# Layer-0 aggregation: the split between counted and gathered edge groups, and the schedule of gathered bodies beside the counted pairs on the Vector, Scalar and Tensor engines

A Trainium2 kernel in raw Bass, reviewed for correctness before it was run.

## The reference

~~~python
import numpy as np
import jax
import jax.numpy as jnp
def _softmax(x, axis=-1):
    return jax.nn.softmax(x, axis=axis)
def _gelu(x):
    return jax.nn.gelu(x, approximate=True)
def _silu(x):
    return jax.nn.silu(x)
def _sigmoid(x):
    return jax.nn.sigmoid(x)
def _layernorm(x, axis=-1, eps=1e-05):
    m = jnp.mean(x, axis=axis, keepdims=True)
    v = jnp.var(x, axis=axis, keepdims=True)
    return (x - m) / jnp.sqrt(v + eps)
def _scatter_add(tgt, idx, src, axis=0):
    return tgt.at[idx].add(src)
def _segment_sum(src, seg, n):
    return jax.ops.segment_sum(src, seg, n)
kernel_name = 'mk_gnn_resnorm_d2_gnn_r8_6657ee'
def setup_inputs(seed: int=0):
    np.random.seed(seed)
    _w = jnp.asarray
    def _rec_inputs():
        import jax
        import jax.numpy as jnp
        _gk = jax.random.key(seed)
        x = -0.000202 + 1 * jax.random.normal(jax.random.fold_in(_gk, 1), (6250, 128), jnp.float32)
        _s = jax.random.randint(jax.random.fold_in(_gk, 2), (100000,), 0, 6250, jnp.int32)
        _d = jax.random.randint(jax.random.fold_in(_gk, 3), (100000,), 0, 6250, jnp.int32)
        _loop = jnp.arange(6250, dtype=jnp.int32)
        src = jnp.concatenate([_s, _d, _loop])
        dst = jnp.concatenate([_d, _s, _loop])
        _o = jnp.argsort(dst, stable=True)
        src = src[_o]
        dst = dst[_o]
        edge_type_9 = jax.random.randint(jax.random.fold_in(_gk, 13), (206250,), 0, 9, jnp.int32)
        return (x, src, dst, edge_type_9)
    x, src, dst, edge_type_9 = _rec_inputs()
    def _L0_gnn_setup():
        import jax, jax.numpy as jnp
        import numpy as np
        NUM_EDGE_TYPES = 8
        HIDDEN = 128
        N_NODES = 6250
        N_EDGES = 75000
        def _gru_cell(x, h, W_ih, W_hh, b_ih, b_hh):
            H = h.shape[-1]
            gi = x @ W_ih.T + b_ih
            gh = h @ W_hh.T + b_hh
            i_r, i_z, i_n = (gi[:, :H], gi[:, H:2 * H], gi[:, 2 * H:])
            h_r, h_z, h_n = (gh[:, :H], gh[:, H:2 * H], gh[:, 2 * H:])
            r = jax.nn.sigmoid(i_r + h_r)
            z = jax.nn.sigmoid(i_z + h_z)
            n = jnp.tanh(i_n + r * h_n)
            return (1.0 - z) * n + z * h
        key = jax.random.key(seed)
        ks = jax.random.split(key, 10)
        H = HIDDEN
        h = jax.random.normal(ks[0], (N_NODES, H), dtype=jnp.float32)
        edge_index = jax.random.randint(ks[1], (2, N_EDGES), 0, N_NODES, dtype=jnp.int32)
        edge_type = jax.random.randint(ks[2], (N_EDGES,), 0, NUM_EDGE_TYPES + 1, dtype=jnp.int32)
        s = 1.0 / np.sqrt(H)
        W_msg = jax.random.uniform(ks[3], (H, H), jnp.float32, -s, s)
        b_msg = jax.random.uniform(ks[4], (H,), jnp.float32, -s, s)
        edge_embed = jax.random.normal(ks[5], (NUM_EDGE_TYPES + 1, H), dtype=jnp.float32)
        W_ih = jax.random.uniform(ks[6], (3 * H, H), jnp.float32, -s, s)
        W_hh = jax.random.uniform(ks[7], (3 * H, H), jnp.float32, -s, s)
        b_ih = jax.random.uniform(ks[8], (3 * H,), jnp.float32, -s, s)
        b_hh = jax.random.uniform(ks[9], (3 * H,), jnp.float32, -s, s)
        return {'h': h, 'edge_index': edge_index, 'edge_type': edge_type, 'num_nodes': N_NODES, 'W_msg': W_msg, 'b_msg': b_msg, 'edge_embed': edge_embed, 'W_ih': W_ih, 'W_hh': W_hh, 'b_ih': b_ih, 'b_hh': b_hh}
    _L0_gnn_all = _L0_gnn_setup()
    _L0_gnn_in = {k: v for k, v in _L0_gnn_all.items() if k in ('W_msg', 'b_msg', 'edge_embed', 'W_ih', 'W_hh', 'b_ih', 'b_hh')}
    del _L0_gnn_all
    def _L1_gnn_setup():
        import jax, jax.numpy as jnp
        import numpy as np
        NEG_SLOPE = 0.2
        key = jax.random.key(seed)
        k1, k2, k3, k4, k5 = jax.random.split(key, 5)
        N, D, E = (1250, 128, 80000)
        feat = jax.random.normal(k1, (N, D), dtype=jnp.float32)
        fc_weight = jax.random.normal(k2, (D, D), dtype=jnp.float32) / jnp.sqrt(jnp.float32(D))
        attn = jax.random.normal(k3, (1, 1, D), dtype=jnp.float32) * 0.1
        eps = jnp.zeros((1,), dtype=jnp.float32)
        src = jax.random.randint(k4, (E,), 0, N, dtype=jnp.int32)
        dst = jax.random.randint(k5, (E,), 0, N, dtype=jnp.int32)
        return {'feat': feat, 'fc_weight': fc_weight, 'attn': attn, 'eps': eps, 'src': src, 'dst': dst}
    _L1_gnn_all = _L1_gnn_setup()
    _L1_gnn_in = {k: v for k, v in _L1_gnn_all.items() if k in ('fc_weight', 'attn', 'eps')}
    del _L1_gnn_all
    return {'x': x, 'src': src, 'dst': dst, 'edge_type_9': edge_type_9, 'L0_gnn_W_msg': _L0_gnn_in['W_msg'], 'L0_gnn_b_msg': _L0_gnn_in['b_msg'], 'L0_gnn_edge_embed': _L0_gnn_in['edge_embed'], 'L0_gnn_W_ih': _L0_gnn_in['W_ih'], 'L0_gnn_W_hh': _L0_gnn_in['W_hh'], 'L0_gnn_b_ih': _L0_gnn_in['b_ih'], 'L0_gnn_b_hh': _L0_gnn_in['b_hh'], 'L1_gnn_fc_weight': _L1_gnn_in['fc_weight'], 'L1_gnn_attn': _L1_gnn_in['attn'], 'L1_gnn_eps': _L1_gnn_in['eps']}
def reference(x, src, dst, edge_type_9, L0_gnn_W_msg, L0_gnn_b_msg, L0_gnn_edge_embed, L0_gnn_W_ih, L0_gnn_W_hh, L0_gnn_b_ih, L0_gnn_b_hh, L1_gnn_fc_weight, L1_gnn_attn, L1_gnn_eps):
    import jax
    import jax.numpy as jnp
    def _L0_gnn_ref(h, edge_index, edge_type, num_nodes, W_msg, b_msg, edge_embed, W_ih, W_hh, b_ih, b_hh):
        import jax, jax.numpy as jnp
        import numpy as np
        NUM_EDGE_TYPES = 8
        HIDDEN = 128
        N_NODES = 6250
        N_EDGES = 75000
        def _gru_cell(x, h, W_ih, W_hh, b_ih, b_hh):
            H = h.shape[-1]
            gi = x @ W_ih.T + b_ih
            gh = h @ W_hh.T + b_hh
            i_r, i_z, i_n = (gi[:, :H], gi[:, H:2 * H], gi[:, 2 * H:])
            h_r, h_z, h_n = (gh[:, :H], gh[:, H:2 * H], gh[:, 2 * H:])
            r = jax.nn.sigmoid(i_r + h_r)
            z = jax.nn.sigmoid(i_z + h_z)
            n = jnp.tanh(i_n + r * h_n)
            return (1.0 - z) * n + z * h
        src = edge_index[0]
        dst = edge_index[1]
        src_h = h[src] @ W_msg.T + b_msg
        emb = edge_embed[jnp.clip(edge_type, 0, NUM_EDGE_TYPES)]
        msg = src_h + emb
        messages = jax.ops.segment_sum(msg, dst, num_segments=num_nodes)
        h_new = _gru_cell(messages, h[:num_nodes], W_ih, W_hh, b_ih, b_hh)
        result = jnp.zeros_like(h).at[:num_nodes].set(h_new)
        return result
    def _L1_gnn_ref(feat, fc_weight, attn, eps, src, dst):
        import jax, jax.numpy as jnp
        import numpy as np
        NEG_SLOPE = 0.2
        N = feat.shape[0]
        proj = feat @ fc_weight.T
        el = proj[src]
        er = proj[dst]
        a = attn.reshape(-1)
        e = jnp.sum(jax.nn.leaky_relu(el + er, NEG_SLOPE) * a, axis=-1)
        gate = jax.nn.sigmoid(jnp.sum(el * er, axis=-1))
        w = jax.nn.sigmoid(e * gate)
        msg = feat[src] * w[:, None]
        neigh_sum = jax.ops.segment_sum(msg, dst, num_segments=N)
        deg = jax.ops.segment_sum(jnp.ones_like(w), dst, num_segments=N)
        neigh = neigh_sum / jnp.maximum(deg, 1.0)[:, None]
        rst = (1.0 + eps[0]) * feat + neigh
        return rst
    edge_index = jnp.stack([src, dst])
    x = _layernorm(x + _L0_gnn_ref(x, edge_index, edge_type_9, 6250, L0_gnn_W_msg, L0_gnn_b_msg, L0_gnn_edge_embed, L0_gnn_W_ih, L0_gnn_W_hh, L0_gnn_b_ih, L0_gnn_b_hh), axis=-1)
    x = _layernorm(x + _L1_gnn_ref(x, L1_gnn_fc_weight, L1_gnn_attn, L1_gnn_eps, src, dst), axis=-1)
    return x
_drawn_inputs = setup_inputs
def setup_inputs(seed=0):
    import zlib
    import numpy as np
    out = dict(_drawn_inputs(seed))
    spreads = {}
    factors = {'L0_gnn_b_ih': 8.0, 'L0_gnn_b_hh': 8.0, 'L1_gnn_fc_weight': 2.898, 'L1_gnn_attn': 3.083}
    for name, (base, spread) in spreads.items():
        noise = np.random.default_rng([zlib.crc32(name.encode()), seed]).standard_normal(out[name].shape)
        drawn = base * np.exp(spread * noise) if base else spread * noise
        out[name] = jnp.asarray(drawn.astype(out[name].dtype))
    for name, factor in factors.items():
        out[name] = (out[name] * factor).astype(out[name].dtype)
    return out
~~~

## The kernel before

This version passed the check below.

Parts that the change does not touch are left out, as marked.

~~~python
from contextlib import ExitStack, contextmanager
import concourse.bass as bass
from concourse import mybir
F32 = mybir.dt.float32
F16 = mybir.dt.float16
BF16 = mybir.dt.bfloat16
I32 = mybir.dt.int32
ALU = mybir.AluOpType
ACT = mybir.ActivationFunctionType
AX = mybir.AxisListType
RMAX = bass.bass_isa.ReduceOp.max
P = 128
CHUNK = 7
NC = 4
GROUP = CHUNK * NC
STEP = 4
NS = GROUP // STEP
EXPAND = 5
TURN = 6
HALF = 3
NODES = P
QUAD = 4
W = 6
CG = P // W
ROWS = CG * W
GB = ROWS // CG
BATCH = 7
RING = 2 * BATCH
CB = 3
GATHERED = 22
LN_EPS = 1e-5
LEAK = 0.2
FAR = 1.0e6
def graph_layers(nc, x, src, dst, edge_type, W_msg, b_msg, edge_embed, W_ih, W_hh, b_ih, b_hh,
                 fc_weight, attn, eps, out):
    N, D = x.shape
    E = src.shape[0]
    NT = edge_embed.shape[0]
    assert D == P and W_ih.shape == (3 * D, D)
    NG = -(-E // (P * GROUP))
    TILES = NG * GROUP
    QN = QUAD * NODES
    NQ = -(-N // QN)
    NTL = NQ * QUAD
    SPANS = -(-N // P)
    NPAD = NTL * NODES
    MAXB = NG * SPANS
    KW = -(-(MAXB + 1) // P)
    GC = NG - GATHERED
    BESIDE = GATHERED - 1
    CT = GC * GROUP
    CGN = CT // CG
    NBK = -(-CT // ROWS)
    CTX = NBK * P
    LO = P - NT
    HI = -(-N // LO)
    HW = HI * W
    PW = 3 * D + NT
    XROW = PW + 1
    WIDE = max(NPAD, NTL * D, HI * ROWS, 4 * CTX)
    assert CT == CGN * CG and CGN % 2 == 0 and BESIDE + 2 < CGN // 2 and (2 * CG) % RING == 0 and (2 * CG) % CB == 0
    assert N + P <= NPAD + 1 and HW <= 512 and PW <= 512 and NBK <= 16 and 3 * CTX <= NTL * D
    assert N * 2203 < 2 ** 24 and all(n * 2203 >> 18 == n // LO for n in range(N))
    rows = nc.dram_tensor("rows", [NPAD, 2 * D], F32).ap()
    parts = nc.dram_tensor("parts", [NPAD, 3 * D], BF16).ap()
    first_of = nc.dram_tensor("first_of", [1, P * KW], I32).ap()
    column_of = nc.dram_tensor("column_of", [1, P * KW], I32).ap()
    first_row = nc.dram_tensor("first_row", [1, P * KW], F32).ap()
    dst_rows = nc.dram_tensor("dst_rows", [P, TILES], F32).ap()
    NBT = -(-TILES // P)
    dst_row = nc.dram_tensor("dst_row", [1, NBT * P * P], F32).ap()
    x_rows = nc.dram_tensor("x_rows", [N, 3 * D], BF16).ap()
    src_rows = nc.dram_tensor("src_rows", [P, TILES], I32).ap()
    type_rows = nc.dram_tensor("type_rows", [P, TILES], F16).ap()
    dst_left = nc.dram_tensor("dst_left", [TILES, P], F32).ap()
    with ExitStack() as whole:
        def sb(name, shape, dt, ctx=whole):
            return ctx.enter_context(nc.sbuf_tensor(name, shape, dt))
        def psum(name, shape, dt, ctx):
            return ctx.enter_context(nc.psum_tensor(name, shape, dt))
        def sem(name):
            return whole.enter_context(nc.semaphore(name))
        nodes = sb("nodes", [NODES, NTL, D], F32)
        work = sb("work", [P, WIDE], F32)
        sums = sb("sums", [P, max(NPAD, 4 * CTX)], F32)
        small_rows = sb("small_rows", [P, max(NPAD, HI * D)], F32)
        counts = small_rows[0:NT, :]
        bodies_i = sb("bodies_i", [P, 1], I32)
# ... lines 89 to 106 left out
        dl = sb("dl", [P, GROUP], F32)
        idx = sb("idx", [P, NC, CHUNK], I32)
        chunk_begun = sem("chunk_begun")
        x_out = sem("x_out")
        @contextmanager
        def every_body(eng):
            bodies = eng.value_load(bodies_i[0:1, 0:1], min_val=1, max_val=MAXB)
            with eng.Fori(0, bodies) as k:
                yield k
        def node_of(eng, k):
            return eng.value_load(first_of[:, bass.ds(k, 1)], min_val=0, max_val=N - 1)
        def column(eng, k):
            return eng.value_load(column_of[:, bass.ds(k, 1)], min_val=0, max_val=TILES - GROUP)
        layer0 = whole.enter_context(ExitStack())
        codes_f = sb("codes_f", [P, HW], F16, layer0)
        iota_h = sb("iota_h", [P, P], F16, layer0)
        x_parts = sb("x_parts", [P, HI, XROW], BF16, layer0)
        tab = sb("tab", [P, 3, max(NBK * ROWS, CT + CG)], F16, layer0)
        column_no = sb("column_no", [P, NBK, GB], F32, layer0)
        base_i = sb("base_i", [1, NBK, GB], I32, layer0)
        with ExitStack() as ph:
# ... lines 128 to 224 left out
            with nc.Block() as block:
                @block.sync
                def _(sp):
# ... lines 228 to 262 left out
                    if br:
                        sp.dma_start(dst_left[bf * ROWS:CT, :], left_f[0:br, bf, :]).then_inc(left_out, 16)
                    sp.wait_ge(dst_done, 1)
                    sp.dma_start(dst_left[CT:TILES, :].rearrange("t e -> (t e)").rearrange("(g p j) -> p g j", p=P,
                                                                                       j=GROUP),
                                 dst_t[:, CT:TILES].rearrange("p (g j) -> p g j", j=GROUP)).then_inc(left_out, 16)
                    sp.dma_start(dst_rows, dst_t[:]).then_inc(dst_out, 16)
                    sp.dma_start(src_rows, src_i[:]).then_inc(dst_out, 16)
# ... lines 271 to 311 left out
                def _(act):
# ... lines 313 to 334 left out
                    def cut_high(i):
                        b0, b1 = half_b[i]
                        act.wait_ge(stage_in[i], 16 * (1 + (i == 1 and xr > 0)))
                        act.copy(x_parts[0:LO, b0:b1, 0:D], stage[0:LO, b0:b1, :]).then_inc(hi_cut, 1)
                    def cut_mid(i):
# ... lines 340 to 354 left out
                def _(pe):
# ... lines 356 to 365 left out
                    pe.matmul(small_ps[0:ROWS, 0:NBK], head_of[0:ROWS, :, :].rearrange("p g t -> p (g t)"),
                              base_f[0:ROWS, :], start=True, stop=True).then_inc(head_summed, 1)
                    pe.matmul(small_ps[0:1, 128:128 + NBK * GB], ones[0:ROWS, :],
                              heads[0:ROWS, :, :].rearrange("p b g -> p (b g)"), start=True, stop=True
# ... lines 370 to 385 left out
                def _(dve):
# ... lines 387 to 401 left out
                    dve.tensor_copy(row_f[:, 0:1], row_i[:, 0:1])
                    dve.tensor_scalar(row_i[:, 1:2], row_i[:, 0:1], 43.0, None, ALU.mult).then_inc(coding, 1)
                    dve.wait_ge(coding, 1)
                    dve.tensor_single_scalar(row_i[:, 1:2], row_i[:, 1:2], 8, ALU.arith_shift_right
# ... lines 406 to 421 left out
                    dve.tensor_tensor(heads[0:ROWS, :, :],
                                      base_f[0:ROWS, :].unsqueeze(2).to_broadcast([ROWS, NBK, GB]),
                                      head_of[0:ROWS, :, 0].unsqueeze(1).to_broadcast([ROWS, NBK, GB]), ALU.mult
                                      ).then_inc(base_done, 1)
                    dve.tensor_scalar(scaled_i, src_w, 2203.0, None, ALU.mult).then_inc(coding, 1)
                    dve.wait_ge(coding, 4)
                    dve.tensor_single_scalar(high_i, scaled_i, 18, ALU.arith_shift_right).then_inc(coding, 1)
# ... lines 429 to 444 left out
                    dve.tensor_tensor(away, near, from_head[0:ROWS, :].unsqueeze(2).to_broadcast(shape), ALU.add
                                      ).then_inc(coding, 1)
                    dve.tensor_scalar(good, near, float(W), None, ALU.is_lt).then_inc(coding, 1)
                    dve.wait_ge(coding, 9)
                    dve.scalar_tensor_tensor(out=good, in0=near, scalar=0.0, in1=good, op0=ALU.is_ge, op1=ALU.mult
# ... lines 450 to 478 left out
                    dve.tensor_reduce(ext[:, NG:2 * NG], dst_t[:].rearrange("p (g j) -> p g j", j=GROUP),
                                      AX.X, ALU.max).then_inc(ext_done, 1)
                    dve.tensor_reduce(ext[:, 0:NG], dst_t[:].rearrange("p (g j) -> p g j", j=GROUP),
                                      AX.X, ALU.min).then_inc(ext_done, 1)
# ... lines 483 to 490 left out
                    dve.wait_ge(ext_done, 4)
                    dve.tensor_scalar(ext[:, 0:NG], ext[:, 0:NG], -1.0, None, ALU.mult).then_inc(ext_done, 1)
                    for i, (b0, b1) in enumerate(half_b):
                        dve.wait_ge(mid_cut, i + 1)
# ... lines 495 to 500 left out
                    dve.wait_ge(ext_reduced, 1)
                    dve.tensor_scalar(low[:], ext_all[:, 0:NG], -1.0, None, ALU.mult).then_inc(prep, 1)
                    dve.tensor_tensor(span_f[:], ext_all[:, NG:2 * NG], ext_all[:, 0:NG], ALU.add).then_inc(prep, 1)
                    dve.wait_ge(prep, 4)
# ... lines 505 to 507 left out
                    dve.wait_ge(prep, 6)
                    dve.tensor_scalar(nwin[:], win_i[:], 1.0, None, ALU.add).then_inc(prep, 1)
                    dve.wait_ge(prep, 7)
                    dve.tensor_tensor_scan(upto[:], unit[:], nwin[:], 0.0, ALU.mult, ALU.add).then_inc(prep, 1)
# ... lines 512 to 525 left out
                    dve.tensor_tensor(trips_i[:], trips_f[:], top[:], ALU.add)
                    dve.scalar_tensor_tensor(out=rest_i[:], in0=top[:], scalar=-float(BESIDE), in1=trips_f[:],
                                             op0=ALU.add, op1=ALU.add)
                    dve.tensor_copy(last_past[:], past[:, :, NG - 1])
# ... lines 530 to 539 left out
                    dve.tensor_tensor(of_k[:, 2, :], k_f[:], of_k[:, 2, :], ALU.subtract).then_inc(prep, 1)
                    dve.tensor_scalar(of_k[:, 1, :], of_k[:, 1, :], low[:, 0:1], None, ALU.add).then_inc(prep, 1)
                    dve.wait_ge(prep, 19)
                    dve.scalar_tensor_tensor(out=first_k[:], in0=of_k[:, 2, :], scalar=float(P), in1=of_k[:, 1, :],
# ... lines 544 to 546 left out
                    dve.wait_ge(prep, 20)
                    dve.tensor_scalar(first_k[:], first_k[:], float(N - 1), None, ALU.min).then_inc(tables_done, 1)
                    dve.wait_ge(tables_done, 2)
                    dve.tensor_copy(first_ki[:], first_k[:]).then_inc(prep, 1)
# ... lines 551 to 553 left out
        with layer0 as ph:
            cols_sb = work[:, 0:HI * ROWS].bitcast(BF16).rearrange("p (u h c) -> p u h c", u=2, c=ROWS)
            left = sb("left", [P, RING, P], BF16, ph)
            right = sb("right", [P, RING, HW], BF16, ph)
            now = sb("now", [P, 2, 3, CG], F32, ph)
            turned_s = sb("turned_s", [P, 2, PW], F32, ph)
            place = sb("place", [P, 2, P], F32, ph)
            c_ps = psum("c_ps", [P, CB, 512], F32, ph)
            span_ps = psum("span_ps", [P, 2, 512], F32, ph)
            out_ps = psum("out_ps", [P, 512], F32, ph)
            got = sb("got0", [P, NC, CHUNK, XROW], BF16, ph)
            hot = sb("hot0", [P, 2, CHUNK, P], BF16, ph)
            body_s = sb("body_s", [P, PW], F32, ph)
# ... lines 567 to 581 left out
            place_done = sem("place_done")
            posted = sem("posted")
            added = sem("added0")
            body_added = sem("body_added")
            body_posted = sem("body_posted")
            at_begun = sem("at_begun")
            body_in = sem("body_in")
            body_begun = sem("body_begun")
            body_taken = sem("body_taken")
            idx_in = [sem(f"idx_in0_{c}") for c in range(NC)]
            gathered = [sem(f"gathered0_{c}") for c in range(NC)]
            dl_done = sem("dl_done0")
            hot_done = sem("hot_done0")
            summed = sem("summed0")
            drained = sem("drained")
            ft, fr = N // NODES, N % NODES
            PAIRS = CGN // 2
            POST, BLOCKS = 5, 2
            TILE_AT = {5 + 36 * n // GROUP: n for n in range(GROUP)}
            HOT_AT = {1 + 10 * c: c for c in range(NC)}
            POST_AT, ADD_AT = 2, 2 * CG - RING
            assert max(TILE_AT) < 2 * CG and len(TILE_AT) == GROUP
            @contextmanager
            def every_left(eng):
                trips = eng.value_load(trips_i[0:1, 0:1], min_val=1, max_val=2 * MAXB)
                with eng.Fori(0, trips) as k:
                    yield k
            @contextmanager
            def every_rest(eng):
                trips = eng.value_load(rest_i[0:1, 0:1], min_val=1, max_val=2 * MAXB)
                with eng.Fori(0, trips) as k:
                    yield k
            with nc.Block() as block:
                @block.sync
                def _(sp):
                    body, bodies, tmp = (sp.alloc_register(f"{name}_left") for name in ("body", "bodies", "tmp"))
                    sp.reg_mov(body, sp.value_load(skip_i[0:1, 0:1], min_val=1, max_val=MAXB))
                    sp.reg_mov(bodies, sp.value_load(bodies_i[0:1, 0:1], min_val=1, max_val=MAXB))
                    with every_left(sp) as k:
                        at_body = sp.snap(body, min_val=0, max_val=P * KW - 1)
                        col = column(sp, at_body)
                        sp.wait_ge(body_taken, k + 1)
# ... lines 624 to 629 left out
                        sp.dma_start(at_now[0:1, 0:1], first_of[:, bass.ds(at_body, 1)]).then_inc(body_in, 16)
                        for c in range(NC):
                            sp.wait_ge(summed, NC * k + c + 1)
                            sp.sem_inc(body_begun, 1)
                            sp.dma_start(idx[:, c, :], src_rows[:, bass.ds(col + c * CHUNK, CHUNK)]
# ... lines 635 to 646 left out
                def _(pool):
# ... lines 648 to 651 left out
                    with every_left(pool) as k:
                        for c in range(NC):
                            pool.wait_ge(idx_in[c], 16 * k + 16)
                            pool.sem_inc(chunk_begun, 1)
                            for i in range(CHUNK):
                                pool.indirect_dma_start(
                                    got[:, c, i, 0:3 * D], None, x_rows,
                                    bass.IndirectOffsetOnAxis(ap=idx[:, c, i:i + 1], axis=0)
                                ).then_inc(gathered[c], 16)
                @block.vector
                def _(dve):
# ... lines 663 to 671 left out
                    def place_of(g, h):
                        dve.tensor_scalar(place[0:ROWS, h, :], iota_f[0:ROWS, :],
                                          column_no[0:ROWS, :, :].rearrange("p b g -> p (b g)")[:, bass.ds(g, 1)],
                                          None, ALU.is_equal).then_inc(place_done, 1)
                    def base_of(g):
                        return dve.value_load(base_i[:].rearrange("o b g -> o (b g)")[:, bass.ds(g, 1)],
                                              min_val=0, max_val=N - 1)
                    def begin_body(j, now_at):
                        dve.wait_ge(body_in, 64 * j + 64)
                        dve.wait_ge(hot_done, NC * j + 1)
                        dve.tensor_scalar(dl[:], dst_now[:], first_now[:], None, ALU.subtract).then_inc(dl_done, 1)
                        dve.sem_inc(body_begun, 1)
                        dve.reg_mov(now_at, dve.value_load(at_now[0:1, 0:1], min_val=0, max_val=N - 1))
                    def make_hot(j, c):
                        if c == 0:
                            dve.wait_ge(dl_done, j + 1)
                        dve.wait_ge(summed, NC * j + c + NC - 1)
                        dve.tensor_tensor(
                            got[:, c, :, 3 * D:PW],
                            type_now[:, c * CHUNK:(c + 1) * CHUNK].unsqueeze(2).to_broadcast([P, CHUNK, NT]),
                            iota_f[:, 0:NT].unsqueeze(1).to_broadcast([P, CHUNK, NT]), ALU.is_equal)
                        dve.tensor_tensor(
                            hot[:, c % 2, :, :],
                            iota_f[:].unsqueeze(1).to_broadcast([P, CHUNK, P]),
                            dl[:, c * CHUNK:(c + 1) * CHUNK].unsqueeze(2).to_broadcast([P, CHUNK, P]),
                            ALU.is_equal).then_inc(hot_done, 1)
                        if c == NC - 1:
                            dve.wait_ge(hot_done, NC * j + NC + 1)
                            dve.sem_inc(body_taken, 1)
                    def add_body(j, at, groups):
                        dve.wait_ge(body_posted, j + 3)
                        dve.wait_ge(added, 2 * groups + 2)
                        dve.wait_ge(body_added, 2 * j + 4)
                        dve.tensor_tensor(sums[:, bass.ds(at, P)], sums[:, bass.ds(at, P)], body_ps[:, 0:P], ALU.add
                                          ).then_inc(body_added, 1)
                        dve.tensor_tensor(counts[:, bass.ds(at, P)], counts[:, bass.ds(at, P)],
                                          body_ps[0:NT, P:2 * P], ALU.add).then_inc(body_added, 1)
                    body_at, last_at = dve.alloc_register("body_at"), dve.alloc_register("last_at")
                    dve.reg_mov(body_at, 0)
                    dve.reg_mov(last_at, 0)
                    def make_pair(k, first, beside):
                        for h in range(2):
                            g = 2 * k + h
                            dve.wait_ge(now_done, g + 1)
                            if not (first and h == 0):
                                dve.sem_inc(at_begun, 1)
                            at = None if first else base_of(g - 2)
                            for t in range(CG):
                                n, s = 2 * CG * k + CG * h + t, (CG * h + t) % RING
                                if beside and CG * h + t == 0:
                                    begin_body(k - 1, body_at)
                                if beside and CG * h + t in HOT_AT:
                                    make_hot(k - 1, HOT_AT[CG * h + t])
                                if beside and CG * h + t == ADD_AT:
                                    add_body(k - 2, dve.snap(last_at, min_val=0, max_val=N - 1), 2 * k - 1)
                                    dve.reg_mov(last_at, body_at)
                                if t % BATCH == 0:
                                    if not first or CG * h + t >= RING:
                                        dve.wait_ge(counted, n - BATCH)
                                    dve.tensor_tensor(
                                        left[:, s:s + BATCH, LO:P],
                                        now[:, h, 2, t:t + BATCH].unsqueeze(2).to_broadcast([P, BATCH, NT]),
                                        iota_f[:, 0:NT].unsqueeze(1).to_broadcast([P, BATCH, NT]), ALU.is_equal)
                                dve.tensor_scalar(left[:, s, 0:LO], iota_h[:, 0:LO], now[:, h, 0, t:t + 1], None,
                                                  ALU.is_equal)
                                dve.tensor_scalar(right[:, s, :], codes_f[:], now[:, h, 1, t:t + 1], None,
                                                  ALU.is_equal).then_inc(made, 1)
                                if t == 2 * BATCH - 1:
                                    if not (first and h == 0):
                                        dve.wait_ge(made, CG * g)
                                    columns_of(g + 1, 1 - h)
                            if not first:
                                add_group(g - 2, at)
                            if not (first and h == 0):
                                place_of(g - 1, 1 - h)
                    dve.sem_inc(added, 2)
                    dve.sem_inc(body_added, 2)
                    dve.sem_inc(body_taken, 1)
                    dve.sem_inc(hot_done, 1)
                    dve.memset(body_s[:], 0.0).then_inc(zeroed0, 1)
                    columns_of(0, 0)
                    make_pair(0, True, False)
                    dve.wait_ge(zeroed0, 3)
                    with dve.Fori(1, BESIDE + 1) as k:
                        make_pair(k, False, True)
                    with dve.Fori(BESIDE + 1, PAIRS) as k:
                        make_pair(k, False, False)
                    add_group(CGN - 2, base_of(CGN - 2))
                    place_of(CGN - 1, 1)
                    add_group(CGN - 1, base_of(CGN - 1))
                    add_body(BESIDE - 1, dve.snap(last_at, min_val=0, max_val=N - 1), CGN)
                    with every_rest(dve) as k:
                        j = k + BESIDE
                        begin_body(j, body_at)
                        for c in range(NC):
                            make_hot(j, c)
                        add_body(j, dve.snap(body_at, min_val=0, max_val=N - 1), CGN)
                @block.scalar
                def _(act):
                    def copy_sums(g, h):
                        act.wait_ge(applied, g + 1)
                        act.wait_ge(posted, g + 1)
                        act.copy(turned_s[0:ROWS, h, :], span_ps[0:ROWS, h, 0:PW]).then_inc(s_copied, 1)
                    def drain(j):
                        act.wait_ge(summed, NC * j + NC + NC)
                        act.wait_ge(body_posted, j + 2)
                        act.copy(body_s[:], sum_ps[:, 0:PW]).then_inc(drained, 1)
                    def copy_pair(k, first, beside):
                        for h in range(2):
                            g = 2 * k + h
                            for t in range(CG):
                                n = 2 * CG * k + CG * h + t
                                act.wait_ge(counted, n + 1)
                                if t == 0 and not first:
                                    act.wait_ge(applied, g - 1)
                                act.copy(cols_sb[:, h, :, t * W:(t + 1) * W],
                                         c_ps[:, (CG * h + t) % CB, 0:HW].rearrange("p (h d) -> p h d", d=W)
                                         ).then_inc(c_copied, 1)
                                if t == BLOCKS and not first:
                                    copy_sums(g - 2, h)
                    act.sem_inc(s_copied, 2)
                    act.sem_inc(drained, 1)
                    copy_pair(0, True, False)
                    with act.Fori(1, BESIDE + 1) as k:
                        copy_pair(k, False, True)
                        drain(k - 1)
                    with act.Fori(BESIDE + 1, PAIRS) as k:
                        copy_pair(k, False, False)
                    copy_sums(CGN - 2, 0)
                    copy_sums(CGN - 1, 1)
                    with every_rest(act) as k:
                        j = k + BESIDE
                        drain(j)
                @block.tensor
                def _(pe):
                    def apply(g, h, b0, b1):
                        for b in range(b0, b1):
                            mm = pe.matmul(span_ps[0:ROWS, h, 0:PW], cols_sb[:, h, b, :], x_parts[:, b, 0:PW],
                                           start=(b == 0), stop=(b == HI - 1))
                            if b == HI - 1:
                                mm.then_inc(applied, 1)
                    def ready(g):
                        pe.wait_ge(c_copied, CG * g + CG)
                        pe.wait_ge(s_copied, g + 1)
                    def post(g, h):
                        pe.wait_ge(s_copied, g + 3)
# ... lines 818 to 822 left out
                        pe.matmul(out_ps[0:NT, P:2 * P], turned_s[0:ROWS, h, 3 * D:PW], place[0:ROWS, h, :],
                                  start=True, stop=True).then_inc(posted, 1)
                    def sum_tile(j, n):
                        c, i = n // CHUNK, n % CHUNK
                        if i == 0:
                            pe.wait_ge(gathered[c], 16 * CHUNK * j + 16 * CHUNK)
                            pe.wait_ge(hot_done, NC * j + c + 2)
                        if n == 0:
                            pe.wait_ge(drained, j + 1)
                        mm = pe.matmul(sum_ps[:, 0:PW], hot[:, c % 2, i, :], got[:, c, i, 0:PW],
                                       start=(n == 0), stop=(n == GROUP - 1))
                        if i == CHUNK - 1:
                            mm.then_inc(summed, 1)
                    def post_body(j):
                        pe.wait_ge(drained, j + 2)
                        pe.wait_ge(body_added, 2 * j + 4)
                        for i in range(3):
                            pe.matmul(body_ps[:, 0:P], body_s[:, i * D:(i + 1) * D], ident[:],
                                      start=(i == 0), stop=(i == 2))
                        pe.matmul(body_ps[0:NT, P:2 * P], body_s[:, 3 * D:PW], ident[:],
                                  start=True, stop=True).then_inc(body_posted, 1)
                    def count_pair(k, first, beside):
                        steps = CG - BLOCKS
                        for h in range(2):
                            g = 2 * k + h
                            for t in range(CG):
                                n, s = 2 * CG * k + CG * h + t, (CG * h + t) % RING
                                pe.wait_ge(made, n + 1)
                                if not first or CG * h + t >= CB:
                                    pe.wait_ge(c_copied, n - CB + 1)
                                pe.matmul(c_ps[:, (CG * h + t) % CB, 0:HW], left[:, s, :], right[:, s, :],
                                          start=True, stop=True).then_inc(counted, 1)
                                if t >= BLOCKS and not (first and h == 0):
                                    if t == BLOCKS:
                                        ready(g - 1)
                                    apply(g - 1, 1 - h, HI * (t - BLOCKS) // steps, HI * (t - BLOCKS + 1) // steps)
                                if t == POST and not first:
                                    post(g - 2, h)
                                if beside and CG * h + t == POST_AT:
                                    post_body(k - 2)
                                if beside and CG * h + t in TILE_AT:
                                    sum_tile(k - 1, TILE_AT[CG * h + t])
                    pe.sem_inc(posted, 2)
                    pe.sem_inc(summed, NC)
                    pe.sem_inc(body_posted, 1)
                    count_pair(0, True, False)
                    pe.wait_ge(zeroed0, 3)
                    with pe.Fori(1, BESIDE + 1) as k:
                        count_pair(k, False, True)
                    with pe.Fori(BESIDE + 1, PAIRS) as k:
                        count_pair(k, False, False)
                    ready(CGN - 1)
                    apply(CGN - 1, 1, 0, HI)
                    post(CGN - 2, 0)
                    post(CGN - 1, 1)
                    post_body(BESIDE - 1)
                    with every_rest(pe) as k:
                        for n in range(GROUP):
                            sum_tile(k + BESIDE, n)
                        post_body(k + BESIDE)
        with ExitStack() as ph:
            msg = sb("msg", [P, QN], F32, ph)
            r_s = sb("r_s", [P, QN], F32, ph)
            z_s = sb("z_s", [P, QN], F32, ph)
            n_s = sb("n_s", [P, QN], F32, ph)
            t_s = sb("t_s", [P, QN], F32, ph)
            d_s = sb("d_s", [P, QN], F32, ph)
            msg_ps = psum("msg_ps", [P, 512], F32, ph)
            r_ps = psum("r_ps", [P, 512], F32, ph)
# ... lines 892 to 913 left out
            with nc.Block() as block:
                @block.tensor
                def _(pe):
                    def turn_y(q):
# ... lines 918 to 921 left out
                        for i in range(QUAD):
                            tile = q * QUAD + i
                            pe.matmul(deg_ps[:, tile:tile + 1], counts[:, tile * NODES:(tile + 1) * NODES],
                                      ones[0:NT, :], start=True, stop=True)
                            t = pe.transpose(turn_ps[:, q % 2, i * NODES:(i + 1) * NODES],
                                             work[:, tile * NODES:(tile + 1) * NODES], ident[:])
# ... lines 928 to 936 left out
                    for q in range(NQ):
                        cols = cols_of(q)
                        pe.wait_ge(msg_copied, q + 1)
                        pe.matmul(msg_ps[:, 0:QN], wT[:, 0, :], sums[:, cols], start=True, stop=False)
                        pe.matmul(msg_ps[:, 0:QN], table[:], counts[:, cols], start=False, stop=True
                                  ).then_inc(msg_done, 1)
                        pe.wait_ge(z_done, q + 1)
                        pe.wait_ge(pre_done, 2 * q + 2)
                        pe.matmul(r_ps[:, 0:QN], wT[:, 5, :], work[:, cols], start=True, stop=False)
                        pe.matmul(z_ps[:, 0:QN], wT[:, 6, :], work[:, cols], start=True, stop=False)
                        pe.matmul(h_ps[:, 0:QN], wT[:, 7, :], work[:, cols], start=True, stop=True)
                        pe.wait_ge(msg_copied, q + 2)
                        pe.matmul(r_ps[:, 0:QN], wT[:, 2, :], msg[:], start=False, stop=True).then_inc(gates, 1)
                        pe.matmul(i_ps[:, 0:QN], wT[:, 4, :], msg[:], start=True, stop=True).then_inc(gates, 1)
                        pe.matmul(z_ps[:, 0:QN], wT[:, 3, :], msg[:], start=False, stop=True).then_inc(gates, 1)
                        if q:
                            turn_y(q - 1)
# ... lines 954 to 984 left out
                def _(dve):
# ... lines 986 to 1017 left out
                    dve.wait_ge(aggr_done, NTL)
                    dve.tensor_scalar(rstd[:], moments[:, :, 1], LN_EPS, None, ALU.add).then_inc(spread, 1)
                    dve.tensor_scalar(rdeg[:], deg_ps[:, 0:NTL], 1.0, None, ALU.max).then_inc(stats_done, 1)
                    dve.wait_ge(stats_done, NTL + 1)
                    dve.reciprocal(rdeg[:], rdeg[:])
# ... lines 1023 to 1149 left out
        with ExitStack() as ph:
# ... lines 1151 to 1198 left out
            LATE = 2
            with nc.Block() as block:
                @block.sync
                def _(sp):
# ... lines 1203 to 1221 left out
                    with every_body(sp) as k:
# ... lines 1223 to 1233 left out
                        for c in range(NS):
                            if c in (0, HALF + 1):
                                sp.wait_ge(er_done, NS * k + (HALF if c == 0 else NS) + 1)
                                sp.sem_inc(body_begun, 1)
                                load_window(c > 0, at_next)
# ... lines 1239 to 1267 left out
                def _(dve):
# ... lines 1269 to 1277 left out
                    def larger(c, n):
                        dve.wait_ge(leaked, n + 2)
                        dve.tensor_tensor(l_s[:], r_s[:], er_of(c), ALU.max).then_inc(l_done, 1)
                    def score(c, n):
                        dve.wait_ge(l_done, n + 3)
# ... lines 1283 to 1286 left out
                    def gated(c, n):
                        dve.wait_ge(gate_done, n + 2)
                        dve.wait_ge(e_done, n + 2)
                        dve.tensor_tensor(eg_s[:, c, :], e_s[:, c, :], gate_s[:, c, :], ALU.mult
                                          ).then_inc(eg_done, 1)
                    def add_body(at, k):
                        dve.wait_ge(summed, NS * k + NS)
                        dve.tensor_tensor(sums[:, bass.ds(at, P)], sums[:, bass.ds(at, P)],
# ... lines 1295 to 1435 left out
        with ExitStack() as ph:
# ... lines 1437 to 1444 left out
            S = 2 + 2 * QUAD
            HERE = NTL * 3 // 4 // QUAD * QUAD + QUAD if NQ > 4 else NTL
# ... lines 1447 to 1450 left out
            with nc.Block() as block:
# ... lines 1452 to 1465 left out
                def _(dve):
# ... lines 1467 to 1483 left out
                    dve.wait_ge(steps, S * NQ + 1)
                    dve.tensor_scalar(rstd[:], moments[:, :, 1], LN_EPS, None, ALU.add).then_inc(spread, 1)
                    dve.wait_ge(spread, 2)
                    dve.reciprocal(rstd[:], rstd[:]).then_inc(spread, 1)
# ... lines 1488 to 1515 left out
_INS = ['x', 'src', 'dst', 'edge_type_9', 'L0_gnn_W_msg', 'L0_gnn_b_msg', 'L0_gnn_edge_embed', 'L0_gnn_W_ih',
        'L0_gnn_W_hh', 'L0_gnn_b_ih', 'L0_gnn_b_hh', 'L1_gnn_fc_weight', 'L1_gnn_attn', 'L1_gnn_eps']
def kernel(**inputs):
# ... lines 1519 to 1524 left out
    for name in _INS:
        a = _np.ascontiguousarray(inputs[name])
        arrays[f"in_{name}_dram"] = a
        args.append(nc.dram_tensor(f"in_{name}_dram", a.shape, _mybir.dt.from_np(a.dtype), kind="ExternalInput").ap())
    out = nc.dram_tensor("out_0_dram", inputs['x'].shape, _mybir.dt.float32, kind="ExternalOutput").ap()
# ... lines 1530 to 1533 left out
~~~

## The change

The kernel aggregates most edge groups by counting and the last ones by gathering, with gathered bodies run in the gaps of the counted pairs. The change gathers fewer groups (19 instead of 22) and spreads three bodies evenly over four pairs, instead of placing one body in every pair. Each engine unrolls a round of four pairs. Python tables map a position in the round to the body step that belongs there: begin, hot, tile, drain, post or add. An explicit wait now orders a body's addition into `sums` and `counts` before the group addition that follows in the same half.

~~~diff
--- before.py
+++ after.py
@@ -26,9 +26,11 @@
 GB = ROWS // CG
 BATCH = 7
 RING = 2 * BATCH
 CB = 3
-GATHERED = 22
+GATHERED = 19
+ROUND = 4
+PER_ROUND = 3
 LN_EPS = 1e-5
 LEAK = 0.2
 FAR = 1.0e6
 def graph_layers(nc, x, src, dst, edge_type, W_msg, b_msg, edge_embed, W_ih, W_hh, b_ih, b_hh,
@@ -57,9 +59,9 @@
     HW = HI * W
     PW = 3 * D + NT
     XROW = PW + 1
     WIDE = max(NPAD, NTL * D, HI * ROWS, 4 * CTX)
-    assert CT == CGN * CG and CGN % 2 == 0 and BESIDE + 2 < CGN // 2 and (2 * CG) % RING == 0 and (2 * CG) % CB == 0
+    assert CT == CGN * CG and CGN % 2 == 0 and BESIDE % PER_ROUND == 0 and (2 * CG) % RING == 0 and (2 * CG) % CB == 0
     assert N + P <= NPAD + 1 and HW <= 512 and PW <= 512 and NBK <= 16 and 3 * CTX <= NTL * D
     assert N * 2203 < 2 ** 24 and all(n * 2203 >> 18 == n // LO for n in range(N))
     rows = nc.dram_tensor("rows", [NPAD, 2 * D], F32).ap()
     parts = nc.dram_tensor("parts", [NPAD, 3 * D], BF16).ap()
@@ -596,12 +598,18 @@
             drained = sem("drained")
             ft, fr = N // NODES, N % NODES
             PAIRS = CGN // 2
             POST, BLOCKS = 5, 2
-            TILE_AT = {5 + 36 * n // GROUP: n for n in range(GROUP)}
-            HOT_AT = {1 + 10 * c: c for c in range(NC)}
-            POST_AT, ADD_AT = 2, 2 * CG - RING
-            assert max(TILE_AT) < 2 * CG and len(TILE_AT) == GROUP
+            ROUNDS = BESIDE // PER_ROUND
+            SPACE = 2 * CG * ROUND // PER_ROUND
+            TILE_AT = {SPACE * u + 5 + (SPACE - 6) * n // GROUP: (u, n) for u in range(PER_ROUND) for n in range(GROUP)}
+            HOT_AT = {SPACE * u + 1 + SPACE // NC * c: (u, c) for u in range(PER_ROUND) for c in range(NC)}
+            BEGIN_AT = {SPACE * u: u for u in range(PER_ROUND)}
+            POST_AT = {SPACE * u + 2: u - 1 for u in range(PER_ROUND)}
+            ADD_AT = {SPACE * u + SPACE // 2: u - 1 for u in range(PER_ROUND)}
+            DRAIN_AT = {SPACE * u + SPACE - 1: u for u in range(PER_ROUND)}
+            assert len(TILE_AT) == GROUP * PER_ROUND and max(TILE_AT) < 2 * CG * ROUND
+            assert 1 + ROUNDS * ROUND <= PAIRS and 2 * CG * ROUND == SPACE * PER_ROUND
             @contextmanager
             def every_left(eng):
                 trips = eng.value_load(trips_i[0:1, 0:1], min_val=1, max_val=2 * MAXB)
                 with eng.Fori(0, trips) as k:
@@ -708,24 +716,29 @@
                                           body_ps[0:NT, P:2 * P], ALU.add).then_inc(body_added, 1)
                     body_at, last_at = dve.alloc_register("body_at"), dve.alloc_register("last_at")
                     dve.reg_mov(body_at, 0)
                     dve.reg_mov(last_at, 0)
-                    def make_pair(k, first, beside):
+                    def make_pair(k, first, p=None, r=None):
                         for h in range(2):
                             g = 2 * k + h
                             dve.wait_ge(now_done, g + 1)
                             if not (first and h == 0):
                                 dve.sem_inc(at_begun, 1)
                             at = None if first else base_of(g - 2)
+                            body_before = None
                             for t in range(CG):
                                 n, s = 2 * CG * k + CG * h + t, (CG * h + t) % RING
-                                if beside and CG * h + t == 0:
-                                    begin_body(k - 1, body_at)
-                                if beside and CG * h + t in HOT_AT:
-                                    make_hot(k - 1, HOT_AT[CG * h + t])
-                                if beside and CG * h + t == ADD_AT:
-                                    add_body(k - 2, dve.snap(last_at, min_val=0, max_val=N - 1), 2 * k - 1)
+                                at_round = None if p is None else 2 * CG * p + CG * h + t
+                                if at_round in BEGIN_AT:
+                                    begin_body(PER_ROUND * r + BEGIN_AT[at_round], body_at)
+                                if at_round in HOT_AT:
+                                    u, c = HOT_AT[at_round]
+                                    make_hot(PER_ROUND * r + u, c)
+                                if at_round in ADD_AT:
+                                    add_body(PER_ROUND * r + ADD_AT[at_round],
+                                             dve.snap(last_at, min_val=0, max_val=N - 1), g - 2)
                                     dve.reg_mov(last_at, body_at)
+                                    body_before = PER_ROUND * r + ADD_AT[at_round]
                                 if t % BATCH == 0:
                                     if not first or CG * h + t >= RING:
                                         dve.wait_ge(counted, n - BATCH)
                                     dve.tensor_tensor(
@@ -739,8 +752,10 @@
                                 if t == 2 * BATCH - 1:
                                     if not (first and h == 0):
                                         dve.wait_ge(made, CG * g)
                                     columns_of(g + 1, 1 - h)
+                            if body_before is not None:
+                                dve.wait_ge(body_added, 2 * body_before + 6)
                             if not first:
                                 add_group(g - 2, at)
                             if not (first and h == 0):
                                 place_of(g - 1, 1 - h)
@@ -749,14 +764,15 @@
                     dve.sem_inc(body_taken, 1)
                     dve.sem_inc(hot_done, 1)
                     dve.memset(body_s[:], 0.0).then_inc(zeroed0, 1)
                     columns_of(0, 0)
-                    make_pair(0, True, False)
+                    make_pair(0, True)
                     dve.wait_ge(zeroed0, 3)
-                    with dve.Fori(1, BESIDE + 1) as k:
-                        make_pair(k, False, True)
-                    with dve.Fori(BESIDE + 1, PAIRS) as k:
-                        make_pair(k, False, False)
+                    with dve.Fori(0, ROUNDS) as r:
+                        for p in range(ROUND):
+                            make_pair(ROUND * r + p + 1, False, p, r)
+                    with dve.Fori(ROUNDS * ROUND + 1, PAIRS) as k:
+                        make_pair(k, False)
                     add_group(CGN - 2, base_of(CGN - 2))
                     place_of(CGN - 1, 1)
                     add_group(CGN - 1, base_of(CGN - 1))
                     add_body(BESIDE - 1, dve.snap(last_at, min_val=0, max_val=N - 1), CGN)
@@ -775,9 +791,9 @@
                     def drain(j):
                         act.wait_ge(summed, NC * j + NC + NC)
                         act.wait_ge(body_posted, j + 2)
                         act.copy(body_s[:], sum_ps[:, 0:PW]).then_inc(drained, 1)
-                    def copy_pair(k, first, beside):
+                    def copy_pair(k, first, p=None, r=None):
                         for h in range(2):
                             g = 2 * k + h
                             for t in range(CG):
                                 n = 2 * CG * k + CG * h + t
@@ -788,16 +804,19 @@
                                          c_ps[:, (CG * h + t) % CB, 0:HW].rearrange("p (h d) -> p h d", d=W)
                                          ).then_inc(c_copied, 1)
                                 if t == BLOCKS and not first:
                                     copy_sums(g - 2, h)
+                                at_round = None if p is None else 2 * CG * p + CG * h + t
+                                if at_round in DRAIN_AT:
+                                    drain(PER_ROUND * r + DRAIN_AT[at_round])
                     act.sem_inc(s_copied, 2)
                     act.sem_inc(drained, 1)
-                    copy_pair(0, True, False)
-                    with act.Fori(1, BESIDE + 1) as k:
-                        copy_pair(k, False, True)
-                        drain(k - 1)
-                    with act.Fori(BESIDE + 1, PAIRS) as k:
-                        copy_pair(k, False, False)
+                    copy_pair(0, True)
+                    with act.Fori(0, ROUNDS) as r:
+                        for p in range(ROUND):
+                            copy_pair(ROUND * r + p + 1, False, p, r)
+                    with act.Fori(ROUNDS * ROUND + 1, PAIRS) as k:
+                        copy_pair(k, False)
                     copy_sums(CGN - 2, 0)
                     copy_sums(CGN - 1, 1)
                     with every_rest(act) as k:
                         j = k + BESIDE
@@ -840,9 +859,9 @@
                             pe.matmul(body_ps[:, 0:P], body_s[:, i * D:(i + 1) * D], ident[:],
                                       start=(i == 0), stop=(i == 2))
                         pe.matmul(body_ps[0:NT, P:2 * P], body_s[:, 3 * D:PW], ident[:],
                                   start=True, stop=True).then_inc(body_posted, 1)
-                    def count_pair(k, first, beside):
+                    def count_pair(k, first, p=None, r=None):
                         steps = CG - BLOCKS
                         for h in range(2):
                             g = 2 * k + h
                             for t in range(CG):
@@ -857,21 +876,24 @@
                                         ready(g - 1)
                                     apply(g - 1, 1 - h, HI * (t - BLOCKS) // steps, HI * (t - BLOCKS + 1) // steps)
                                 if t == POST and not first:
                                     post(g - 2, h)
-                                if beside and CG * h + t == POST_AT:
-                                    post_body(k - 2)
-                                if beside and CG * h + t in TILE_AT:
-                                    sum_tile(k - 1, TILE_AT[CG * h + t])
+                                at_round = None if p is None else 2 * CG * p + CG * h + t
+                                if at_round in POST_AT:
+                                    post_body(PER_ROUND * r + POST_AT[at_round])
+                                if at_round in TILE_AT:
+                                    u, i = TILE_AT[at_round]
+                                    sum_tile(PER_ROUND * r + u, i)
                     pe.sem_inc(posted, 2)
                     pe.sem_inc(summed, NC)
                     pe.sem_inc(body_posted, 1)
-                    count_pair(0, True, False)
+                    count_pair(0, True)
                     pe.wait_ge(zeroed0, 3)
-                    with pe.Fori(1, BESIDE + 1) as k:
-                        count_pair(k, False, True)
-                    with pe.Fori(BESIDE + 1, PAIRS) as k:
-                        count_pair(k, False, False)
+                    with pe.Fori(0, ROUNDS) as r:
+                        for p in range(ROUND):
+                            count_pair(ROUND * r + p + 1, False, p, r)
+                    with pe.Fori(ROUNDS * ROUND + 1, PAIRS) as k:
+                        count_pair(k, False)
                     ready(CGN - 1)
                     apply(CGN - 1, 1, 0, HI)
                     post(CGN - 2, 0)
                     post(CGN - 1, 1)
~~~

## The check

The check is the build for the chip, then a run in the instruction-level simulator with its race detector on. The run must end, and the outputs must be finite and agree with the reference within bounds. The ways it can end:

A. it passes
B. a data race: two accesses to the same memory (SBUF, PSUM or DRAM) that nothing orders, a PSUM bank conflict among them
C. a semaphore race: a wait that different increments can meet, or an increment or clear that is not ordered with a wait and can change what the wait sees
D. deadlock or hang: instructions wait on each other for ever, whether the build finds the cycle, the simulator stops, or the run times out
E. NaN or inf turns up in an output or on the way
F. wrong values: finite, but they differ from the reference by more than the check allows
G. a read of memory that was never written or still holds another tile's data, or an access out of bounds
H. the build refuses the kernel: no space, an operand or instruction that the hardware rules do not allow, or a check of the builder such as low-precision accumulation
I. the chip stops the program with an error

## The review, before the run

**Sizes.** E = 206250 gives NG = 58 and TILES = 1624. GC goes from 36 to 39, CT from 1008 to 1092, CGN from 48 to 52, PAIRS from 24 to 26 and BESIDE from 21 to 18. ROUNDS = 6, SPACE = 56 and 168 = 56·3. The loops cover pair 0, pairs 1..24 in rounds, and `Fori(25, 26)`. All visible asserts hold, among them 3·CTX = 3456 ≤ 6656.

**Schedule tables.**
- Begin is at 56u and hot at 56u + {1, 15, 29, 43}.
- Tiles run from 56u+5 to 56u+53 and are distinct, because 50/28 > 1. There are 84 of them, the last at 165.
- Post is at 56u+2, add at 56u+28 and drain at 56u+55.
- Pairs without a round give `at_round = None`, which is in no table.

**Hot against tile order.** Chunk 3 starts on PE at position 42, but its `make_hot` sits at DVE position 43, an inversion the old tables lacked.
- PE at 42 has already issued that position's `counted` increment.
- To reach 43, DVE needs only older `counted` values and `summed >= 4j+6`. That means chunk 1, whose last tile is at PE position 28.
- For u=0 a half ends at 41. Its `add_group` presumably needs PE's post at t=5, position 26, already passed. There is no cycle.

**Body semaphores.**
- `drained` starts at 1, so `post_body(j)` waiting for j+2 needs drain(j). PE at 58 waits for ACT at 55, which needs PE tile 55 and the sums at 53. This is safe.
- `body_posted` starts at 1 and counts j = -1 first, so it is j+3 after post j. `add_body` waits for exactly that.
- `body_added` starts at 2 and is 2j+6 after add j. The new wait `2 * body_before + 6` matches, including 4 for j = -1.
- The tail needs `body_added` 38, `drained` 19 and `body_posted` 20. All are reached.

**sums and counts.** `add_body` waits for `added >= 2(g-2)+2`. Before half g, groups 0..g-3 have been added, which is g-2 groups, so the value is right in either half. The new `body_added` wait closes the opposite order. `body_before` is reset every half.

**Registers.** Begin u writes `body_at`. Add u uses a snap of `last_at` (body u-1) and then moves `body_at` into it. This holds across round boundaries and into the tail.

**Buffers.**
- `hot[c % 2]`: `make_hot` waits until chunk c-2 is summed.
- `dl`: `begin_body` waits for all hots of the previous body.
- `dst_now`, `type_now` and `at_now`: reloaded only after `body_taken`.
- `got`: the gather follows `summed` through `idx_in`.
- `sum_ps`: tile 0 waits for `drained`.
- `body_s`: drain waits for `body_posted`.
- `body_ps`: post waits for `body_added`.

**Banks and rings.** `c_ps`, `span_ps`, `out_ps`, `sum_ps` and `body_ps` remain separate, so interleaved accumulation groups do not clear one another's written bits (the Trainium skill, "PSUM — Partial Sum Buffer"). The factors 42 % 14 and 42 % 3 stay zero, so ring slots agree across unrolled pairs.

**Remaining bodies.** `rest_i` subtracts BESIDE = GATHERED - 1, and each of the 19 groups has at least one body, so `rest_i` is at least 1.

**Least trusted place.** NBK goes from 8 to 9 and the last block becomes partial: 1092 - 8·126 = 84 rows, where before it was full. The branch `if br:` now runs and adds 16 to `left_out`. The matmuls over `base_f[0:ROWS, :]` read all 126 rows of that block, so its 42 pad rows must be initialised. That code is mostly not shown. The explicit branch, `max(NBK * ROWS, CT + CG)` for `tab`, and 54 base slots for 52 groups show that the partial case was provided for.

**Smaller doubts.** `tab` grows by 630 bytes per partition in an already full SBUF. The extra 84 tiles must each span at most W = 6 nodes for all their edges to be counted. At about 33 edges per node that is very likely. Exact counting and the bf16 parts are unchanged.

Chances: A 0.84, B 0.03, C 0.01, D 0.03, E 0.02, F 0.03, G 0.01, H 0.03, I 0.00.

Forecast: A

## The result

The version passed the check. It also gave the right result on a Trainium2 chip.

## An earlier try

An earlier version of this change failed with a data race:

~~~text
RaceCondition: Single-core race (core 0)
READ(sums) without proper synchronization with prior op WRITE(sums) which is DVE instruction #246, but this READ is only synchronized with DVE instructions through #245.
Prior Instruction I-899 : DVE TensorTensor out=[dt.float32@sums_set:R[DVE_tmp_902][[6656, 128], [1, 128]]] in=[dt.float32@sums_set:R[DVE_tmp_902][[6656, 128], [1, 128]], dt.float32@body_ps_set:[[512, 128], [1, 128]]] op=AluOpType.add  update:S[body_added]++1
Current Instruction I-959 : DVE TensorTensor out=[dt.float32@sums_set:R[DVE_tmp_962][[6656, 128], [1, 128]]] in=[dt.float32@sums_set:R[DVE_tmp_962][[6656, 128], [1, 128]], dt.float32@out_ps_set:[[512, 128], [1, 128]]] op=AluOpType.add  update:S[added0]++1
~~~

From that version to this one:

~~~diff
--- before.py
+++ after.py
@@ -718,45 +718,49 @@
                     dve.reg_mov(body_at, 0)
                     dve.reg_mov(last_at, 0)
                     def make_pair(k, first, p=None, r=None):
                         for h in range(2):
                             g = 2 * k + h
                             dve.wait_ge(now_done, g + 1)
                             if not (first and h == 0):
                                 dve.sem_inc(at_begun, 1)
                             at = None if first else base_of(g - 2)
+                            body_before = None
                             for t in range(CG):
                                 n, s = 2 * CG * k + CG * h + t, (CG * h + t) % RING
                                 at_round = None if p is None else 2 * CG * p + CG * h + t
                                 if at_round in BEGIN_AT:
                                     begin_body(PER_ROUND * r + BEGIN_AT[at_round], body_at)
                                 if at_round in HOT_AT:
                                     u, c = HOT_AT[at_round]
                                     make_hot(PER_ROUND * r + u, c)
                                 if at_round in ADD_AT:
                                     add_body(PER_ROUND * r + ADD_AT[at_round],
                                              dve.snap(last_at, min_val=0, max_val=N - 1), g - 2)
                                     dve.reg_mov(last_at, body_at)
+                                    body_before = PER_ROUND * r + ADD_AT[at_round]
                                 if t % BATCH == 0:
                                     if not first or CG * h + t >= RING:
                                         dve.wait_ge(counted, n - BATCH)
                                     dve.tensor_tensor(
                                         left[:, s:s + BATCH, LO:P],
                                         now[:, h, 2, t:t + BATCH].unsqueeze(2).to_broadcast([P, BATCH, NT]),
                                         iota_f[:, 0:NT].unsqueeze(1).to_broadcast([P, BATCH, NT]), ALU.is_equal)
                                 dve.tensor_scalar(left[:, s, 0:LO], iota_h[:, 0:LO], now[:, h, 0, t:t + 1], None,
                                                   ALU.is_equal)
                                 dve.tensor_scalar(right[:, s, :], codes_f[:], now[:, h, 1, t:t + 1], None,
                                                   ALU.is_equal).then_inc(made, 1)
                                 if t == 2 * BATCH - 1:
                                     if not (first and h == 0):
                                         dve.wait_ge(made, CG * g)
                                     columns_of(g + 1, 1 - h)
+                            if body_before is not None:
+                                dve.wait_ge(body_added, 2 * body_before + 6)
                             if not first:
                                 add_group(g - 2, at)
                             if not (first and h == 0):
                                 place_of(g - 1, 1 - h)
                     dve.sem_inc(added, 2)
                     dve.sem_inc(body_added, 2)
                     dve.sem_inc(body_taken, 1)
                     dve.sem_inc(hot_done, 1)
                     dve.memset(body_s[:], 0.0).then_inc(zeroed0, 1)
~~~

## Why

**The place the earlier try failed.** `add_body` and `add_group` both run on the Vector engine and both add into `sums`. The reported pair is a write that takes `body_ps_set` with `update:S[body_added]++1`, followed by a read that takes `out_ps_set` with `update:S[added0]++1`. That is a body addition followed by a group addition. The two are in program order, but the read was "only synchronized with DVE instructions through #245" and the write is #246. Program order on one engine was not enough for the detector.

**Why the version before the change needed no such wait.** It put the addition at `2 * CG - RING` = 28 and the last hot at 31. Both lie in the half of positions 21..41. The last `make_hot` ends with `dve.wait_ge(hot_done, NC * j + NC + 1)`. That count is met only by that `make_hot`'s own instruction, which is issued after the addition. The wait therefore also covered the addition before `add_group` at the end of the half.

**What the new spacing did.** The addition is now at 56u+28 and the last hot at 56u+43, with halves of 21 positions.
- u=0: addition at 28, half 21..41, last hot at 43. The wait comes after `add_group`.
- u=1: addition at 84, half 84..104, last hot at 99. Still covered.
- u=2: addition at 140, half 126..146, last hot at 155. Not covered.

Two of the three bodies lost an ordering that no line had stated as such.

The other shown waits do not replace it. In the u=0 half the last ring wait, `dve.wait_ge(counted, n - BATCH)` at position 35, reaches back to the matmul of position 27. That matmul needed only the `right` write just before the addition. This fits "#246 … through #245", though the message does not say which u it hit.

**The repair.** `dve.wait_ge(body_added, 2 * body_before + 6)` stands before `add_group`. The semaphore starts at 2. Bodies -1 to j add 2(j+2), so 2j+6 is reached when both additions of body j have finished. By count, 2j+5 would leave the `counts` addition open. 2j+4 would leave both open, because `add_body` has already waited for that value. Neither was run. The wait cannot block for ever, since the increments come from instructions earlier on the same engine. `body_before = None` at each half keeps a wait from being carried into another half.

**The opposite direction.** `add_body` waits `added` for `2 * groups + 2` with groups = g-2. Before the end of half g, groups 0..g-3 have been added, so the value holds in either half. The old constant `2 * k - 1` was right only for the second half, and u=1 and u=2 now add in a first half.

**Hot after tile.** Chunk 3's first tile is at 5 + 50·21//28 = 42 on the Tensor engine, and its hot is at 43 on the Vector engine. The Tensor engine waits there, but it has already issued position 42's `counted` increment. The Vector engine's hot at 43 needs `summed` only for chunk 1, whose last tile is at 28. The run ended, which agrees.

**Drain and post.** The last tile is at 53, the drain at 55 and the next post at 58. The waits inside `drain` and `post_body` are met by steps at earlier positions.

**Not settled.** `add_group`, `columns_of` and most of the preparation of the now partial last block are not printed, so their safety rests on the passing run. No run shows whether the earlier try would have produced wrong values.

## On a chip

The chip gave the right result here, but a right result on a chip does not prove that two accesses are ordered. The Trainium skill, "VectorE: DVE Perf Modes", says the drain does not make a same-engine read-after-write safe, and that a semaphore or one intervening Vector instruction removed the stale read it measured. The earlier try had other Vector instructions between the two additions, so a chip run of it (not run) might not have shown the race.

## The review in hindsight

The forecast was right. The deciding step was the check of `sums` and `counts` in both directions: "`add_body` waits for `added >= 2(g-2)+2`", then "The new `body_added` wait closes the opposite order", together with the count that 2j+6 matches, including 4 for j = -1. That is the pair of accesses on which the earlier try failed.

One step was left short. The review did not say why the wait had become necessary. Setting 28 and 31 in the old tables against 56u+28 and 56u+43 in the new ones, with halves beginning at multiples of 21, shows that the `hot_done` wait had ordered the two additions and no longer does for u=0 and u=2. The place named as least trusted, the partial last block, held in the run. The hot-against-tile inversion was found and closed correctly with numbers.

## What to carry to other kernels

When a schedule is respaced, look for pairs of same-engine accesses that were ordered only by a wait placed between them for another buffer. Moving either access past that wait removes the ordering without touching any line that names the shared buffer. Work out, for every unrolled copy, which waits on the engine's own completions fall between the write and the next read, and whether the count of each reaches as far as the write: here one copy of three was still covered. When a wait is added, count from the semaphore's initial value and make sure it covers the last of the increments, not the first.
